# A change to a kernel

A Trainium2 kernel in raw Bass for eight cores. Each change is traced through the code before it is run; then its result is given, and at the end why.

## The inputs

From the reference program:

~~~python
kernel_name = 'mk_macaron_d1_jaxref_2048_62271c'
def setup_inputs(seed: int = 0):
    np.random.seed(seed)
    _w = jnp.asarray
    def _L0_attn_setup():
        import jax, jax.numpy as jnp
        import numpy as np
        B, T, D, H = (2, 2048, 2048, 16)
        HS = D // H
        key = jax.random.key(seed)
        ks = jax.random.split(key, 5)
        s = 0.02
        return {'x': jax.random.normal(ks[0], (B, T, D), dtype=jnp.float32), 'wq': jax.random.normal(ks[1], (D, D), dtype=jnp.float32) * s, 'wk': jax.random.normal(ks[2], (D, D), dtype=jnp.float32) * s, 'wv': jax.random.normal(ks[3], (D, D), dtype=jnp.float32) * s, 'wo': jax.random.normal(ks[4], (D, D), dtype=jnp.float32) * s}
    _L0_attn_in = _L0_attn_setup()
    def _L0_ffn_setup():
        import jax, jax.numpy as jnp
        import numpy as np
        Q_MAX = 127.0
        def _ste_round(x):
            return x + jax.lax.stop_gradient(jnp.round(x) - x)
        key = jax.random.key(seed)
        k1, k2 = jax.random.split(key)
        B, S, D_IN, D_OUT = (4, 4096, 2048, 2048)
        x = jax.random.normal(k1, (B, S, D_IN), dtype=jnp.float32)
        weight = jax.random.normal(k2, (D_OUT, D_IN), dtype=jnp.float32) / np.sqrt(D_IN)
        return {'x': x, 'weight': weight}
    _L0_ffn_in = _L0_ffn_setup()
    _d = {
        "L0_attn_x": _L0_attn_in["x"],
        "L0_attn_wq": _L0_attn_in["wq"],
        "L0_attn_wk": _L0_attn_in["wk"],
        "L0_attn_wv": _L0_attn_in["wv"],
        "L0_attn_wo": _L0_attn_in["wo"],
        "L0_ffn_weight": _L0_ffn_in["weight"],
    }
    _x0 = _d["L0_attn_x"]
    _d["L0_attn_x"] = jax.random.normal(jax.random.fold_in(jax.random.key(seed), 1), (4, 4096, 2048), dtype=_x0.dtype)
    del _x0
    return _d
~~~

## The kernel

This version passes the check below. Parts that the changes do not touch are left out, as marked.

~~~python
import numpy as np
import concourse.bass as bass
import concourse.mybir as mybir
from concourse.bass_utils import run_bass_kernel_spmd
from contextlib import ExitStack
F32 = mybir.dt.float32
BF16 = mybir.dt.bfloat16
I32 = mybir.dt.int32
AF = mybir.ActivationFunctionType
ALU = mybir.AluOpType
AX = mybir.AxisListType
D = 2048
T = 4096
NT = 32
NIC = 16
H = 16
NHG = H // 2
OWN = 16
EPS = 1e-5
SH = 256.5
WMEAN_INV = 1.0 / (D * D)
def own_tiles(j):
    return [t for t in range(NT) if (0 if (t % 4) in (0, 3) else 1) == j]
MAGIC = 12582912.0
UNITS = [u for t5 in range(8) for u in
         [("k", 0, t5), ("k", 1, t5)] + ([("q", 0, t5), ("q", 1, t5)] if t5 < 4 else [])
         + [("v", tc, t5) for tc in range(4)]]
NU = len(UNITS)
UIDX = {u: n for n, u in enumerate(UNITS)}
NORMED = [n for n, u in enumerate(UNITS) if u[0] != "v"]
NN = len(NORMED)
STEPS = [(qg, dc, side, k) for qg in range(4) for dc in range(2) for side in range(2) for k in range(4 * qg + 4)]
NS = len(STEPS)
FIRST = [s for s in range(NS) if s == 0 or STEPS[s][:2] != STEPS[s - 1][:2]]
NG = len(FIRST)
MASKS = [sum(STEPS[r][3] >= 4 * STEPS[r][0] for r in range(s)) for s in range(NS + 1)]
O_END = [4 * (t + 1) + 4 * max(0, t - 2) for t in range(OWN)]
F_END = [4 * min(t + 3, OWN) + 4 * (t + 1) for t in range(OWN)]
def unit_ends():
    ends, n = [], 0
    for u in range(NU):
        n += 8 if UNITS[u][0] == "v" else 16
        ends.append(n)
        n += u - 2 in NORMED
    return ends, n
UNIT_END, N_FILL = unit_ends()
GROUP_FILL = 8
def filled(s):
    g = sum(f <= s for f in FIRST)
    return GROUP_FILL * g + (N_FILL - GROUP_FILL * NG) * (s + 1) // NS
DONE_AT = [min(s for s in range(NS) if filled(s) >= UNIT_END[u]) for u in range(NU)]
def build():
    nc = bass.Bass("TRN2", target_bir_lowering=False)
    x0 = nc.dram_tensor("x0", [T, D], F32, kind="ExternalInput").ap()
    wqT = nc.dram_tensor("wqT", [D, D], F32, kind="ExternalInput").ap()
    wkT = nc.dram_tensor("wkT", [D, D], F32, kind="ExternalInput").ap()
    wvT = nc.dram_tensor("wvT", [D, D], F32, kind="ExternalInput").ap()
    woT = nc.dram_tensor("woT", [D, D], F32, kind="ExternalInput").ap()
    wfT = nc.dram_tensor("wfT", [D, D], F32, kind="ExternalInput").ap()
    ident_in = nc.dram_tensor("ident_in", [128, 128], F32, kind="ExternalInput").ap()
    maskd_in = nc.dram_tensor("maskd_in", [128, 128], F32, kind="ExternalInput").ap()
    msel_in = nc.dram_tensor("msel_in", [128, OWN], F32, kind="ExternalInput").ap()
    schs_in = nc.dram_tensor("schs_in", [128, 1], F32, kind="ExternalInput").ap()
    y_out = nc.dram_tensor("y_out", [OWN, 128, D], F32, kind="ExternalOutput").ap()
    s_y1own = nc.dram_tensor("s_y1own", [OWN, 128, D], F32, kind="Internal").ap()
    s_ylT = nc.dram_tensor("s_ylT", [NT, 128, NIC * 128], BF16, kind="Internal").ap()
    s_attn = nc.dram_tensor("s_attn", [OWN, 128, D], BF16, kind="Internal").ap()
    s_wq = nc.dram_tensor("s_wq", [NIC, 128, D], BF16, kind="Internal").ap()
    with ExitStack() as ctx:
        def sem(name):
            return ctx.enter_context(nc.semaphore(name))
        def sb(name, shape, dt=F32):
            return ctx.enter_context(nc.sbuf_tensor(name, shape, dt))
        def vec(name):
            return sb(name, [128, 1])
        l_const = sem("l_const")
        l_st = [sem(f"l_st{i}") for i in range(NIC)]
        l_x = [sem(f"l_x{i}") for i in range(5)]
        l_tr = [sem("l_tr0"), sem("l_tr1")]
        l_trx = [sem("l_trx0"), sem("l_trx1")]
        l_ylT = [sem("l_ylT0"), sem("l_ylT1")]
        l_y1st = [sem("l_y1st0"), sem("l_y1st1")]
        l_wqst = sem("l_wqst")
        l_str = [sem(f"l_str{i}") for i in range(3)]
        l_w = [sem("l_w0"), sem("l_w1")]
        l_atst = [sem(f"l_atst{i}") for i in range(4)]
        l_wo = sem("l_wo")
        l_wq = sem("l_wq")
        l_at = [sem("l_at0"), sem("l_at1")]
        l_y = [sem(f"l_y{i}") for i in range(5)]
        l_tr2 = [sem("l_tr2_0"), sem("l_tr2_1")]
        l_out = [sem(f"l_out{i}") for i in range(5)]
        c_v = sem("c_v")
        v_init = sem("v_init")
        v_wabs = sem("v_wabs")
        v_wsum = sem("v_wsum")
        v_wq = sem("v_wq")
        v_mean = sem("v_mean")
        v_r = sem("v_r")
        v_y1 = sem("v_y1")
        v_var2 = sem("v_var2")
        v_nb = sem("v_nb")
# ... lines 103 to 126 left out
        p_wsum = sem("p_wsum")
        p_ffn = sem("p_ffn")
        p_u = sem("p_u")
        p_nrm = sem("p_nrm")
# ... lines 131 to 160 left out
        def at(name, kb, shape, dt=F32):
            return nc.alloc_sbuf_tensor_at(name, shape, dt, offset=a0 + int(kb * 1024))
        wq = at("wq", 0, [128, NIC, D], BF16)
        stage = [at(f"stage{i}", 8 + 8 * i, [128, D]) for i in range(NIC)]
        xbuf = [at(f"xbuf{i}", 64 + 8 * i, [128, D]) for i in range(5)]
        xfirst = [at(f"xfirst{i}", 164 + 8 * i, [128, D]) for i in range(3)]
        y1b = [at(f"y1b{i}", 104 + 8 * i, [128, D]) for i in range(2)]
        y1ln = [at(f"y1ln{i}", 120 + 4 * i, [128, D], BF16) for i in range(2)]
        ylnT = [at(f"ylnT{i}", 128 + 4 * i, [128, NIC, 128], BF16) for i in range(2)]
        xmA = at("xmA", 136, [128, D])
        xqb = [at(f"xqb{i}", 144 + 4 * i, [128, D], BF16) for i in range(2)]
        xqTb = [at(f"xqTb{i}", kb, [128, NIC, 128], BF16) for i, kb in enumerate((152, 156, 192))]
        sqA = at("sqA", 160, [128, D], BF16)
        absA = at("absA", 188, [128, D], BF16)
        def x_of(t):
            return xfirst[t] if t < 3 else xbuf[t % 5]
        def xqT_of(t):
            return xqTb[2] if t == 2 else xqTb[t % 2]
        Kt = [at(f"Kt{i}", 97 * i, [128, 2, T], BF16) for i in range(2)]
        Vh = [at(f"Vh{i}", 97 * i + 16, [128, NT, 2, 129], BF16) for i in range(2)]
# ... lines 181 to 194 left out
        ps = ctx.enter_context(nc.psum_tensor("ps", [128, 4096], F32))
        def bank(i, n=512):
            return ps[:, i * 512:i * 512 + n]
        Sps = [bank(0), bank(1), bank(2)]
        obank = ps[:, 3 * 512:5 * 512].rearrange("p (b f) -> p b f", b=2)[:, :, 0:258].rearrange(
            "p b (l f) -> p b l f", l=2)
        nbank = bank(5)
        pbank = [bank(6), bank(7)]
        blk = ctx.enter_context(nc.Block())
        @blk.sync
        def _(y):
            def load_x(t):
                if t == 3:
                    y.wait_ge(v_wq, 12)
                if t >= 8:
                    y.wait_ge(v_y1, 4 * (t - 5) + 4)
                y.dma_start(x_of(t)[:, :], x0[t * 128:(t + 1) * 128, :]).then_inc(l_x[t % 5], 16)
            def trans_x(t):
                y.wait_ge(a_xq, t + 1)
                if t >= 3:
                    y.wait_ge(p_ffn, 4 * max(t - 2, 1) + 4)
                y.dma_start_transpose(out=xqT_of(t)[:, :, :], in_=xqb[t % 2][:, :]).then_inc(l_trx[t % 2], 16)
            def trans_y(t):
                b = t % 2
                y.wait_ge(a_yln, t + 1)
                if t >= 2:
                    y.wait_ge(l_ylT[b], 16 * (t // 2))
                y.dma_start_transpose(out=ylnT[b][:, :, :], in_=y1ln[b][:, :]).then_inc(l_tr[b], 16)
            def load_stream(m):
                t5 = m % 8
                if m < 8:
                    y.wait_ge(l_ylT[0], 16 * (2 * t5 + 2))
                    y.wait_ge(l_ylT[1], 16 * (2 * t5 + 2))
                if m == 1:
                    y.wait_ge(p_ffn, 4 * NT)
                    y.wait_ge(v_y1, 4 * NT)
                    y.wait_ge(l_wqst, 128)
                if m >= 3:
                    y.wait_ge(p_u, NU * ((m - 3) // 8) + UIDX[("v", 3, (m - 3) % 8)] + 1)
                y.dma_start(ylstr[m % 3].ap().rearrange("p q c n -> p q (c n)"),
                            s_ylT[4 * t5:4 * t5 + 4, :, :].rearrange("q p f -> p q f")).then_inc(l_str[m % 3], 16)
            for n in range(NIC):
                y.dma_start(stage[n][:, :], wfT[n * 128:(n + 1) * 128, :]).then_inc(l_st[n], 16)
                if n in (1, 4, 7):
                    load_x(n // 3)
            for t in range(3):
                trans_x(t)
            load_x(3)
            load_x(4)
            for t in range(2, NT):
                if t + 3 < NT:
                    load_x(t + 3)
                if t + 1 < NT:
                    trans_x(t + 1)
                if t == 2:
                    trans_y(0)
                trans_y(t - 1)
                if t >= 17 and t < 25:
                    c = slice((t - 17) * 2, (t - 17) * 2 + 2)
                    if t == 17:
                        y.wait_ge(v_wq, NIC)
                    y.dma_start(s_wq[c, :, :].rearrange("c p f -> p c f"), wq[:, c, :]).then_inc(l_wqst, 16)
                if t == 26:
                    load_stream(0)
            load_stream(1)
            trans_y(NT - 1)
            def store_attn(hg, qg):
                y.wait_ge(v_att, NG * hg + 2 * qg + 2)
                y.dma_start(s_attn[4 * qg:4 * qg + 4, :, hg * 256:(hg + 1) * 256].rearrange("t p d -> p t d"),
                            attn_sb[:, 4 * qg:4 * qg + 4, :]).then_inc(l_atst[qg], 16)
            def load_at(t):
                y.wait_ge(l_atst[t // 4], 16 * NHG)
                if t == 1:
                    for qg in range(4):
                        y.wait_ge(l_atst[qg], 16 * NHG)
                    y.wait_ge(p_pv, NS * NHG)
                if t >= 2:
                    y.wait_ge(p_c, O_END[t - 2])
                y.dma_start_transpose(out=atb[t % 2][:, :, :], in_=s_attn[t, :, :]).then_inc(l_at[t % 2], 16)
            def load_y(t):
                if t == 2:
                    y.wait_ge(p_pv, NS * NHG)
                if t >= 5:
                    y.wait_ge(l_out[t % 5], 16 * (t // 5))
                y.dma_start(ybuf[t % 5][:, :], s_y1own[t, :, :]).then_inc(l_y[t % 5], 16)
            def trans_xq(t):
                y.wait_ge(a_xq3, t + 1)
                if t >= 2:
                    y.wait_ge(p_c, F_END[t - 2])
                y.dma_start_transpose(out=xq2T[t % 2][:, :, :], in_=xq2b[t % 2][:, :]).then_inc(l_tr2[t % 2], 16)
            def store_out(t):
                y.wait_ge(v_c, F_END[t])
                y.dma_start(y_out[t, :, :], ybuf[t % 5][:, :]).then_inc(l_out[t % 5], 16)
            for m in range(2, 11):
                load_stream(m)
            for hg in range(NHG):
                m0 = 8 * (hg + 1)
                store_attn(hg, 0)
                if hg < NHG - 1:
                    load_stream(m0 + 3)
                    store_attn(hg, 1)
                    load_stream(m0 + 4)
                    load_stream(m0 + 5)
                    store_attn(hg, 2)
                    for m in range(m0 + 6, m0 + 11):
                        if m < 8 * NHG:
                            load_stream(m)
                    store_attn(hg, 3)
                if hg == NHG - 2:
                    y.wait_ge(p_u, NU * NHG)
                    y.wait_ge(p_nrm, NN * NHG)
                    for half in range(2):
                        y.dma_start(wq2[half][:, :, :], s_wq[half * 8:half * 8 + 8, :, :].rearrange("c p f -> p c f")
                                    ).then_inc(l_wq, 16)
                    y.wait_ge(l_y1st[0], 16 * (OWN // 2))
                    y.wait_ge(l_y1st[1], 16 * (OWN // 2))
                    load_y(0)
                    load_y(1)
            store_attn(NHG - 1, 1)
            load_at(0)
            store_attn(NHG - 1, 2)
            store_attn(NHG - 1, 3)
            load_y(2)
            load_at(1)
            for t in range(OWN):
                if t >= 1 and t + 2 < OWN:
                    load_y(t + 2)
                if t + 2 < OWN:
# ... lines 323 to 331 left out
        def _(g):
# ... lines 333 to 335 left out
            g.dma_start(st_schs[:, :], schs_in[:, :]).then_inc(l_const, 16)
            g.wait_ge(v_y1, 12)
            for hg in range(NHG):
                st = hg % 2
                if hg == 1:
                    g.wait_ge(p_ffn, 4 * NT)
                    g.wait_ge(v_y1, 4 * NT)
                    g.wait_ge(l_wqst, 128)
                if hg >= 2:
                    g.wait_ge(p_u, NU * (hg - 1))
                c0 = hg * 256
                for n, src in (("k", wkT), ("v", wvT), ("q", wqT)):
                    g.dma_start(wsl[st][n][:, :, :], src.rearrange("(c p) o -> p c o", p=128)[:, :, c0:c0 + 256]
                                ).then_inc(l_w[st], 16)
            g.wait_ge(p_u, NU * NHG)
            g.wait_ge(p_pv, NS * (NHG - 1))
            g.dma_start(u2[:, :, :], woT.rearrange("(c p) o -> p c o", p=128)).then_inc(l_wo, 16)
        @blk.tensor
        def _(e):
            e.wait_ge(l_const, 64)
            def ffn_chunk(t, oc):
                n = 4 * t + oc
                if oc == 0:
                    e.wait_ge(l_trx[t % 2], 16 * (t // 2 + 1))
                if n >= 8:
                    e.wait_ge(v_y1, n - 7)
                for ic in range(NIC):
                    mm = e.matmul(bank(n % 8), xqT_of(t)[:, ic, :], wq[:, ic, oc * 512:(oc + 1) * 512],
                                  start=(ic == 0), stop=(ic == NIC - 1))
                mm.then_inc(p_ffn, 1)
            e.wait_ge(v_init, 5)
            e.wait_ge(v_wsum, 1)
            e.matmul(bank(5, 1), ones_f[:, :], st_mx[:, :], start=True, stop=True).then_inc(p_wsum, 1)
            e.wait_ge(l_trx[0], 16)
            e.wait_ge(l_trx[1], 16)
            for ic in range(NIC):
                e.wait_ge(v_wq, ic + 1)
                for n in range(8):
                    mm = e.matmul(bank(n), xqT_of(n // 4)[:, ic, :], wq[:, ic, n % 4 * 512:(n % 4 + 1) * 512],
                                  start=(ic == 0), stop=(ic == NIC - 1))
                    if ic == NIC - 1:
                        mm.then_inc(p_ffn, 1)
            for t in range(2, NT):
                for oc in range(4):
                    ffn_chunk(t, oc)
            def projections(hg):
                st = hg % 2
                e.wait_ge(l_w[st], 48 * (hg // 2 + 1))
                for u, (kind, j, t5) in enumerate(UNITS):
                    n = NU * hg + u
                    m = 8 * hg + t5
                    if kind == "k" and j == 0:
                        e.wait_ge(l_str[m % 3], 16 * (m // 3 + 1))
                    if n >= 2:
                        e.wait_ge(v_ev, n - 1)
                    else:
                        e.wait_ge(v_y1, 4 * NT - 1 + n)
                    for ic in range(NIC):
                        if kind == "v":
                            mm = e.matmul(pbank[n % 2][:, 0:256], ylstr[m % 3][:, j, ic, :], wsl[st]["v"][:, ic, :],
                                          start=(ic == 0), stop=(ic == NIC - 1))
                        else:
                            mm = e.matmul(pbank[n % 2], wsl[st][kind][:, ic, j * 128:(j + 1) * 128],
                                          ylstr[m % 3][:, :, ic, :], start=(ic == 0), stop=(ic == NIC - 1))
                        if ic == NIC - 1:
                            mm.then_inc(p_u, 1)
                        if kind != "v" or ic % 2 == 1:
                            yield
                    if u - 2 in NORMED:
                        q = NN * hg + NORMED.index(u - 2)
                        e.wait_ge(a_nsq, q + 1)
                        if q == 0:
                            e.wait_ge(v_y1, 4 * NT)
                        else:
                            e.wait_ge(v_nmax, q)
                        e.matmul(nbank, ones_b[:, :], chsc[q % 2][:, :], start=True, stop=True).then_inc(p_nrm, 1)
                        yield
            def scores(g):
                hg, s = g // NS, g % NS
                qg, dc, side, k = STEPS[s]
                off = max(0, k - 4 * qg) * 128
                kcol = (16 * side + k) * 128
                e.wait_ge(v_ev, NU * hg + 1 + max(UIDX[("q", dc, qg)], UIDX[("k", dc, 4 * side + k // 4)]))
                if g >= 3:
                    e.wait_ge(a_exp, g - 2)
                e.matmul(Sps[g % 3][:, off:512], Kt[hg % 2][:, dc, kcol:kcol + 128],
                         Qt[hg % 2][:, dc, qg * 512 + off:qg * 512 + 512], start=True, stop=True).then_inc(p_s, 1)
            def values(g):
# ... lines 424 to 430 left out
                if k >= 4 * qg:
                    e.wait_ge(v_mask, MASKS[NS] * hg + MASKS[s] + 1)
                for li in range(max(0, k - 4 * qg), 4):
                    mm = e.matmul(obank[:, li // 2, li % 2, :], Pt[g % 4][:, li * 128:(li + 1) * 128],
                                  Vh[hg % 2][:, kt, dc, :], start=(s in FIRST and li % 2 == 0),
                                  stop=(side == 1 and k == 4 * qg + li), skip_group_check=True)
                mm.then_inc(p_pv, 1)
            for _ in projections(0):
# ... lines 439 to 441 left out
            for hg in range(NHG):
                fill = projections(hg + 1) if hg + 1 < NHG else iter(())
                for s in range(NS):
                    g = NS * hg + s
                    if g + 2 < NS * NHG:
                        scores(g + 2)
                    n_fill = filled(s) - (filled(s - 1) if s else 0)
                    for _ in range(n_fill - n_fill // 2):
                        next(fill, None)
# ... lines 451 to 458 left out
            def o_tile(t):
                nonlocal n_c
                e.wait_ge(l_at[t % 2], 16 * (t // 2 + 1))
                if t == 0:
                    e.wait_ge(l_wo, 16)
                for oc in range(4):
                    if n_c >= 8:
                        e.wait_ge(v_c, n_c - 7)
                    for ic in range(NIC):
                        mm = e.matmul(bank(n_c % 8), atb[t % 2][:, ic, :], u2[:, ic, oc * 512:(oc + 1) * 512],
                                      start=(ic == 0), stop=(ic == NIC - 1))
                    mm.then_inc(p_c, 1)
                    n_c += 1
            def f_tile(t):
                nonlocal n_c
                e.wait_ge(l_tr2[t % 2], 16 * (t // 2 + 1))
                if t == 0:
                    e.wait_ge(l_wq, 32)
                for oc in range(4):
                    if n_c >= 8:
                        e.wait_ge(v_c, n_c - 7)
                    for ic in range(NIC):
                        mm = e.matmul(bank(n_c % 8), xq2T[t % 2][:, ic, :],
                                      wq2[ic // 8][:, ic % 8, oc * 512:(oc + 1) * 512],
                                      start=(ic == 0), stop=(ic == NIC - 1))
                    mm.then_inc(p_c, 1)
# ... lines 485 to 493 left out
        def _(a):
            a.wait_ge(v_init, 5)
            def xm_of(t):
                a.wait_ge(v_mean, t + 1)
                if t >= 1:
                    a.wait_ge(a_xq, t)
                a.activation(out=negm[:, :], in_=mv[:, 0:1], func=AF.Copy, scale=-1.0).then_inc(a_negm, 1)
                a.wait_ge(a_negm, t + 1)
                a.activation(out=xmA[:, :], in_=x_of(t)[:, :], func=AF.Identity,
                             bias=negm[:, 0:1]).then_inc(a_xm, 1)
            def sig_of(t):
                if t >= 1:
                    a.wait_ge(v_r, t)
                a.activation(out=sig1[:, :], in_=mv[:, 1:2], func=AF.Sqrt, bias=st_eps[:, 0:1]).then_inc(a_sig, 1)
            def xq_of(t):
                a.wait_ge(v_r, t + 1)
                if t >= 2:
                    a.wait_ge(l_trx[t % 2], 16 * (t // 2))
                a.activation(out=xqb[t % 2][:, :], in_=xmA[:, :], func=AF.Copy, bias=-MAGIC).then_inc(a_xq, 1)
            def square_of(t):
                a.wait_ge(v_y1, 4 * t + 4)
                if t >= 1:
                    a.wait_ge(a_sq, t)
                a.activation(out=sqA[:, :], in_=y1b[t % 2][:, :], func=AF.Square,
                             accum_out=sq2[t % 2][:, :]).then_inc(a_sq, 1)
            def sig2_of(t):
                a.wait_ge(v_var2, t + 1)
                a.activation(out=sig2[:, :], in_=var2[:, :], func=AF.Sqrt, bias=st_eps[:, 0:1]).then_inc(a_sig2, 1)
            def yln_of(t):
                b = t % 2
                a.wait_ge(v_nb, t + 1)
                if t >= 2:
                    a.wait_ge(l_tr[b], 16 * (t // 2))
                a.activation(out=y1ln[b][:, :], in_=y1b[b][:, :], func=AF.Identity, scale=inv2[b][:, 0:1],
                             bias=nb2[b][:, 0:1]).then_inc(a_yln, 1)
            def store_y1(t):
                a.wait_ge(v_y1, 4 * t + 4)
                a.dma_start(s_y1own[t, :, :], y1b[t % 2][:, :]).then_inc(l_y1st[t % 2], 16)
            def store_ylT(t):
                a.wait_ge(l_tr[t % 2], 16 * (t // 2 + 1))
                a.dma_start(s_ylT[t, :, :], ylnT[t % 2].ap().rearrange("p c n -> p (c n)")).then_inc(l_ylT[t % 2], 16)
            for n in range(0, NIC, 2):
                a.wait_ge(l_st[n], 16)
                if n >= 2:
                    a.wait_ge(a_wabs, n // 2)
                a.activation(out=absA[:, :], in_=stage[n][:, :], func=AF.Abs,
                             accum_out=wabs[:, n:n + 1]).then_inc(a_wabs, 1)
                if n in (4, 8, 12):
                    a.wait_ge(l_x[n // 4 - 1], 16)
                    xm_of(n // 4 - 1)
                    sig_of(n // 4 - 1)
                if n in (6, 10, 14):
                    xq_of(n // 4 - 1)
            a.wait_ge(v_wsum, 2)
            for c in range(NIC):
                a.activation(out=stage[c][:, :], in_=stage[c][:, :], func=AF.Copy,
                             scale=wsc_inv[:, 0:1]).then_inc(a_z, 1)
            xm_of(3)
            sig_of(3)
            square_of(0)
            xq_of(3)
            sig2_of(0)
            yln_of(0)
            store_y1(0)
            for t in range(2, NT):
                square_of(t - 1)
                if t - 1 < OWN:
                    store_y1(t - 1)
                if t + 2 < NT:
                    xm_of(t + 2)
                    sig_of(t + 2)
                sig2_of(t - 1)
                yln_of(t - 1)
                if t + 2 < NT:
                    xq_of(t + 2)
                store_ylT(t - 2)
            square_of(NT - 1)
            sig2_of(NT - 1)
            yln_of(NT - 1)
            store_ylT(NT - 2)
            store_ylT(NT - 1)
            def square_norm(hg, i):
                u = NORMED[i]
                kind, j, t5 = UNITS[u]
                q = NN * hg + i
                a.wait_ge(v_ev, NU * hg + u + 1)
                if q >= 2:
                    a.wait_ge(p_nrm, q - 1)
                src = (Kt if kind == "k" else Qt)[hg % 2]
                a.activation(out=chsc[q % 2][:, :], in_=src[:, j, t5 * 512:(t5 + 1) * 512],
                             func=AF.Square).then_inc(a_nsq, 1)
            a.wait_ge(a_sq, NT)
            def exp_bias(hg):
                a.wait_ge(v_nprod, hg + 1)
                a.activation(out=root[:, :], in_=nprod[:, :], func=AF.Sqrt).then_inc(a_root, 1)
                a.wait_ge(a_root, hg + 1)
                a.activation(out=negc[hg % 2][:, :], in_=root[:, :], func=AF.Copy, scale=-1.0).then_inc(a_negc, 1)
            for i in range(NN):
                square_norm(0, i)
            exp_bias(0)
            a.wait_ge(l_tr[0], 16 * (NT // 2))
            a.wait_ge(l_tr[1], 16 * (NT // 2))
            for hg in range(NHG):
                i = 0
                a.wait_ge(a_negc, hg + 1)
                for s, (qg, dc, side, k) in enumerate(STEPS):
                    g = NS * hg + s
                    off = max(0, k - 4 * qg) * 128
                    a.wait_ge(p_s, g + 1)
                    if g >= 4:
                        a.wait_ge(p_pv, g - 3)
                    a.activation(out=Pt[g % 4][:, off:512], in_=Sps[g % 3][:, off:512], func=AF.Exp,
                                 bias=negc[hg % 2][:, dc:dc + 1]).then_inc(a_exp, 1)
                    while hg + 1 < NHG and i < NN and (DONE_AT[NORMED[i]] + 3 <= s or s == NS - 1):
                        square_norm(hg + 1, i)
                        i += 1
                    if hg + 1 < NHG and s == min(NS - 1, DONE_AT[NORMED[-1] + 2] + 3):
                        exp_bias(hg + 1)
            a.wait_ge(p_pv, NS * NHG)
# ... lines 613 to 628 left out
        def _(v):
            n_c = 0
            def seq(ins):
                nonlocal n_c
                n_c += 1
                ins.then_inc(c_v, 1)
                v.wait_ge(c_v, n_c)
# ... lines 636 to 641 left out
            def stats_of(t):
                x = x_of(t)
                v.wait_ge(l_x[t % 5], 16 * (t // 5 + 1))
                for q in range(4):
                    ins = v.bn_stats(bn6[:, q, :], x[:, q * 512:(q + 1) * 512])
                seq(ins)
                if t >= 1:
                    v.wait_ge(a_sig, t)
                v.bn_aggr(mv[:, :], bn6.ap().rearrange("p a b -> p (a b)")).then_inc(v_mean, 1)
            def absmax_of(t):
                v.wait_ge(a_xm, t + 1)
                seq(v.reduce_max(st_am[:, :], xmA[:, :], axis=AX.X, apply_absolute_value=True))
                v.wait_ge(a_sig, t + 1)
                seq(v.reciprocal(st_inv[:, :], sig1[:, :]))
                seq(v.tensor_scalar(out=st_a[:, :], in0=sig1[:, :], scalar1=1e-8, scalar2=st_am[:, 0:1],
                                    op0=ALU.mult, op1=ALU.max))
                seq(v.tensor_scalar(out=st_ra[:, :], in0=st_a[:, :], scalar1=1.0 / 127.0, scalar2=None,
                                    op0=ALU.mult))
                seq(v.reciprocal(st_g[:, :], st_ra[:, :]))
            def round_of(t):
                v.tensor_scalar(out=xmA[:, :], in0=xmA[:, :], scalar1=st_g[:, 0:1], scalar2=MAGIC,
                                op0=ALU.mult, op1=ALU.add).then_inc(v_r, 1)
            def scale_of(t):
                seq(v.scalar_tensor_tensor(out=st_stb[t % 4][:, :], in0=st_a[:, :], scalar=st_inv[:, 0:1],
                                           in1=wscB[:, :], op0=ALU.mult, op1=ALU.mult))
            def y1_of(t, oc):
                b = t % 2
                v.wait_ge(p_ffn, 4 * t + oc + 1)
                if oc == 0 and t >= 2:
                    if t - 2 < OWN:
                        v.wait_ge(l_y1st[b], 16 * (t // 2))
                    v.wait_ge(a_yln, t - 1)
                c = slice(oc * 512, (oc + 1) * 512)
                v.scalar_tensor_tensor(out=y1b[b][:, c], in0=bank((4 * t + oc) % 8), scalar=st_stb[t % 4][:, 0:1],
                                       in1=x_of(t)[:, c], op0=ALU.mult, op1=ALU.add,
                                       accum_out=sum4[b][:, oc:oc + 1]).then_inc(v_y1, 1)
            def mean2_of(t):
                b = t % 2
                v.wait_ge(v_y1, 4 * t + 4)
                if t >= 2:
                    v.wait_ge(a_yln, t - 1)
                seq(v.reduce_sum(cs2[b][:, :], sum4[b][:, :], axis=AX.X))
                seq(v.tensor_scalar(out=st_msq[:, :], in0=cs2[b][:, :], scalar1=cs2[b][:, 0:1],
                                    scalar2=1.0 / (D * D), op0=ALU.mult, op1=ALU.mult))
            def var2_of(t):
                v.wait_ge(a_sq, t + 1)
                v.scalar_tensor_tensor(out=var2[:, :], in0=sq2[t % 2][:, :], scalar=1.0 / D, in1=st_msq[:, :],
                                       op0=ALU.mult, op1=ALU.subtract).then_inc(v_var2, 1)
            def scale2_of(t):
                b = t % 2
                v.wait_ge(a_sig2, t + 1)
                seq(v.reciprocal(inv2[b][:, :], sig2[:, :]))
                v.tensor_scalar(out=nb2[b][:, :], in0=cs2[b][:, :], scalar1=inv2[b][:, 0:1], scalar2=-1.0 / D,
                                op0=ALU.mult, op1=ALU.mult).then_inc(v_nb, 1)
# ... lines 696 to 711 left out
            seq(v.tensor_scalar(out=wsc[:, :], in0=bank(5, 1), scalar1=WMEAN_INV, scalar2=1e-6,
                                op0=ALU.mult, op1=ALU.max))
            v.reciprocal(wsc_inv[:, :], wsc[:, :]).then_inc(v_wsum, 1)
            seq(v.tensor_scalar(out=wscB[:, :], in0=wsc[:, :], scalar1=0.5, scalar2=st_r127[:, 0:1],
# ... lines 716 to 718 left out
            for c in range(NIC):
                v.wait_ge(a_z, c + 1)
                seq(v.tensor_scalar(out=wq[:, c, :], in0=stage[c][:, :], scalar1=MAGIC, scalar2=MAGIC,
                                    op0=ALU.add, op1=ALU.subtract))
                v.tensor_scalar(out=wq[:, c, :], in0=wq[:, c, :], scalar1=1.0, scalar2=-1.0,
                                op0=ALU.min, op1=ALU.max).then_inc(v_wq, 1)
            stats_of(3)
            v.wait_ge(v_wq, NIC)
            for oc in range(4):
                y1_of(0, oc)
            mean2_of(0)
            absmax_of(3)
            round_of(3)
            scale_of(3)
            for oc in range(3):
                y1_of(1, oc)
            var2_of(0)
            scale2_of(0)
# ... lines 737 to 745 left out
                    absmax_of(t + 2)
                y1_of(t, 1)
                if t + 2 < NT:
                    round_of(t + 2)
                    scale_of(t + 2)
                y1_of(t, 2)
            y1_of(NT - 1, 3)
            mean2_of(NT - 1)
            var2_of(NT - 1)
            scale2_of(NT - 1)
            v.wait_ge(p_ffn, 4 * NT)
            v.wait_ge(l_wqst, 128)
            v.wait_ge(l_y1st[0], 16 * (OWN // 2))
            v.wait_ge(l_y1st[1], 16 * (OWN // 2))
            v.wait_ge(a_sq, NT)
            v.wait_ge(l_const, 64)
            seq(v.memset(Vh[0][:, :, :, 128:129], 1.0))
            def evacuate(hg, u):
                kind, j, t5 = UNITS[u]
                n = NU * hg + u
                v.wait_ge(p_u, n + 1)
                pb = pbank[n % 2]
                if kind == "k":
                    v.tensor_copy(Kt[hg % 2][:, j, t5 * 512:(t5 + 1) * 512], pb).then_inc(v_ev, 1)
                elif kind == "q":
                    v.tensor_scalar(out=Qt[hg % 2][:, j, t5 * 512:(t5 + 1) * 512], in0=pb,
                                    scalar1=st_schs[:, 0:1], scalar2=None, op0=ALU.mult).then_inc(v_ev, 1)
                else:
                    v.tensor_copy(Vh[hg % 2][:, 4 * t5 + j, :, 0:128],
                                  pb[:, 0:256].rearrange("p (h f) -> p h f", h=2)).then_inc(v_ev, 1)
            def norm_max(hg, i):
                kind, j, t5 = UNITS[NORMED[i]]
                v.wait_ge(p_nrm, NN * hg + i + 1)
                col = 8 * j + t5 if kind == "k" else 16 + 4 * j + t5
                v.reduce_max(nmx[:, col:col + 1], nbank, axis=AX.X).then_inc(v_nmax, 1)
            def norm_product(hg):
                v.wait_ge(v_nmax, NN * (hg + 1))
                v.reduce_max(kmax[:, :], nmx[:, 0:16].rearrange("p (h n) -> p h n", h=2), axis=AX.X)
                seq(v.reduce_max(qmax[:, :], nmx[:, 16:24].rearrange("p (h n) -> p h n", h=2), axis=AX.X))
                if hg >= 1:
                    v.wait_ge(a_negc, hg)
                v.tensor_mul(nprod[:, :], kmax[:, :], qmax[:, :]).then_inc(v_nprod, 1)
            def unit(hg, u):
                evacuate(hg, u)
                if u - 2 in NORMED:
                    norm_max(hg, NORMED.index(u - 2))
                    if u - 2 == NORMED[-1]:
                        norm_product(hg)
            def mask(g):
                hg, s = g // NS, g % NS
                qg, dc, side, k = STEPS[s]
                if k >= 4 * qg:
                    c0 = (k - 4 * qg) * 128
                    p = Pt[g % 4]
                    v.wait_ge(a_exp, g + 1)
                    if side == 0:
                        v.tensor_mul(p[:, c0:c0 + 128], p[:, c0:c0 + 128], maskd[:, :]).then_inc(v_mask, 1)
                    else:
                        v.tensor_scalar(out=p[:, c0:c0 + 128], in0=p[:, c0:c0 + 128], scalar1=msel[:, k:k + 1],
                                        scalar2=None, op0=ALU.mult).then_inc(v_mask, 1)
            def normalise(n):
                hg, s = n // NG, FIRST[n % NG]
                qg, dc = STEPS[s][:2]
                v.wait_ge(p_pv, NS * hg + (FIRST + [NS])[n % NG + 1])
                seq(v.reciprocal(rsum[:, :, :], obank[:, :, :, 128]))
                if hg >= 1 and dc == 0:
                    v.wait_ge(l_atst[qg], 16 * hg)
                v.tensor_tensor(attn_sb[:, 4 * qg:4 * qg + 4, dc * 128:(dc + 1) * 128].rearrange(
                                    "p (b l) f -> p b l f", b=2), obank[:, :, :, 0:128],
                                rsum.ap().unsqueeze(3).broadcast_to([128, 2, 2, 128]), op=ALU.mult).then_inc(v_att, 1)
            for u in range(NU):
                unit(0, u)
            v.wait_ge(l_tr[0], 16 * (NT // 2))
            v.wait_ge(l_tr[1], 16 * (NT // 2))
            seq(v.memset(Vh[1][:, :, :, 128:129], 1.0))
            for hg in range(NHG):
                u = 0
                for s in range(NS):
                    mask(NS * hg + s)
                    if s in FIRST and hg + s > 0:
                        normalise(NG * hg + FIRST.index(s) - 1)
                    while hg + 1 < NHG and u < NU and DONE_AT[u] < s:
                        unit(hg + 1, u)
                        u += 1
                while hg + 1 < NHG and u < NU:
                    unit(hg + 1, u)
                    u += 1
# ... lines 833 to 836 left out
            def o_chunks(t):
                nonlocal n_chunk
                yb = ybuf[t % 5]
                v.wait_ge(l_y[t % 5], 16 * (t // 5 + 1))
                for oc in range(4):
                    c = slice(oc * 512, (oc + 1) * 512)
                    v.wait_ge(p_c, n_chunk + 1)
                    n_chunk += 1
                    v.tensor_tensor(yb[:, c], bank((n_chunk - 1) % 8), yb[:, c], op=ALU.add).then_inc(v_c, 1)
                    v.wait_ge(v_c, n_chunk)
                    ins = v.bn_stats(bn6[:, oc, :], yb[:, c])
                seq(ins)
                if t >= 1:
                    v.wait_ge(a_sig3, t)
                seq(v.bn_aggr(mv[:, :], bn6.ap().rearrange("p a b -> p (a b)")))
                v.tensor_scalar(out=negm[:, :], in0=mv[:, 0:1], scalar1=-1.0, scalar2=None,
                                op0=ALU.mult).then_inc(v_mean3, 1)
            def quantise(t):
# ... lines 855 to 858 left out
                seq(v.tensor_scalar(out=st_a[:, :], in0=st_am[:, :], scalar1=st_inv[:, 0:1], scalar2=1e-8,
                                    op0=ALU.mult, op1=ALU.max))
                seq(v.reciprocal(st_ra[:, :], st_a[:, :]))
                seq(v.tensor_scalar(out=st_g[:, :], in0=st_ra[:, :], scalar1=127.0, scalar2=st_inv[:, 0:1],
# ... lines 863 to 866 left out
            def f_chunks(t):
                nonlocal n_chunk
                yb = ybuf[t % 5]
                for oc in range(4):
                    c = slice(oc * 512, (oc + 1) * 512)
                    v.wait_ge(p_c, n_chunk + 1)
                    n_chunk += 1
                    v.scalar_tensor_tensor(out=yb[:, c], in0=bank((n_chunk - 1) % 8), scalar=st_stb[t % 4][:, 0:1],
                                           in1=yb[:, c], op0=ALU.mult, op1=ALU.add).then_inc(v_c, 1)
# ... lines 876 to 881 left out
            f_chunks(OWN - 1)
    return nc
def host_inputs(x, wq, wk, wv, wo, wf):
    x = np.asarray(x, dtype=np.float32)
    wts = {n: np.ascontiguousarray(np.asarray(w, dtype=np.float32).T)
# ... lines 887 to 921 left out
~~~

## The check

Each version is built for the chip and then run in the instruction-level simulator with its race detector on. The run must end, and the outputs must be finite and agree with the reference within bounds. A version can fail by a data race, a semaphore race, a deadlock, NaN or inf, wrong values, a read of memory that it has not written, or a refusal by the build. The simulator fills memory that was never written with NaN and refuses most reads of bytes that still belong to an earlier tile.

## Change 1, to the kernel above

~~~diff
--- before.py
+++ after.py
@@ -22,6 +22,9 @@
 def own_tiles(j):
     return [t for t in range(NT) if (0 if (t % 4) in (0, 3) else 1) == j]
 MAGIC = 12582912.0
+ORDER = [t // 2 + OWN * (t % 2) for t in range(NT)]
+def is_own(t):
+    return ORDER[t] < OWN
 UNITS = [u for t5 in range(8) for u in
          [("k", 0, t5), ("k", 1, t5)] + ([("q", 0, t5), ("q", 1, t5)] if t5 < 4 else [])
          + [("v", tc, t5) for tc in range(4)]]
@@ -79,7 +82,7 @@
         l_tr = [sem("l_tr0"), sem("l_tr1")]
         l_trx = [sem("l_trx0"), sem("l_trx1")]
         l_ylT = [sem("l_ylT0"), sem("l_ylT1")]
-        l_y1st = [sem("l_y1st0"), sem("l_y1st1")]
+        l_y1st = sem("l_y1st")
         l_wqst = sem("l_wqst")
         l_str = [sem(f"l_str{i}") for i in range(3)]
         l_w = [sem("l_w0"), sem("l_w1")]
@@ -208,11 +211,11 @@
                     y.wait_ge(v_wq, 12)
                 if t >= 8:
                     y.wait_ge(v_y1, 4 * (t - 5) + 4)
-                y.dma_start(x_of(t)[:, :], x0[t * 128:(t + 1) * 128, :]).then_inc(l_x[t % 5], 16)
+                y.dma_start(x_of(t)[:, :], x0[ORDER[t] * 128:(ORDER[t] + 1) * 128, :]).then_inc(l_x[t % 5], 16)
             def trans_x(t):
                 y.wait_ge(a_xq, t + 1)
                 if t >= 3:
-                    y.wait_ge(p_ffn, 4 * max(t - 2, 1) + 4)
+                    y.wait_ge(p_ffn, 4 * (t - 2) + 4)
                 y.dma_start_transpose(out=xqT_of(t)[:, :, :], in_=xqb[t % 2][:, :]).then_inc(l_trx[t % 2], 16)
             def trans_y(t):
                 b = t % 2
@@ -223,8 +226,7 @@
             def load_stream(m):
                 t5 = m % 8
                 if m < 8:
-                    y.wait_ge(l_ylT[0], 16 * (2 * t5 + 2))
-                    y.wait_ge(l_ylT[1], 16 * (2 * t5 + 2))
+                    y.wait_ge(l_ylT[t5 // 4], 16 * (4 * (t5 % 4) + 4))
                 if m == 1:
                     y.wait_ge(p_ffn, 4 * NT)
                     y.wait_ge(v_y1, 4 * NT)
@@ -239,25 +241,40 @@
                     load_x(n // 3)
             for t in range(3):
                 trans_x(t)
-            load_x(3)
+            for c in range(0, NIC, 2):
+                if c == 10:
+                    load_x(3)
+                y.wait_ge(v_wq, c + 2)
+                y.dma_start(s_wq[c:c + 2, :, :].rearrange("c p f -> p c f"), wq[:, c:c + 2, :]).then_inc(l_wqst, 16)
             load_x(4)
+            def store_ylT(t):
+                y.wait_ge(l_tr[t % 2], 16 * (t // 2 + 1))
+                y.dma_start(s_ylT[ORDER[t], :, :], ylnT[t % 2].ap().rearrange("p c n -> p (c n)")).then_inc(l_ylT[t % 2], 16)
+            def store_y1(t):
+                y.wait_ge(v_y1, 4 * t + 4)
+                y.dma_start(s_y1own[ORDER[t], :, :], y1b[t % 2][:, :]).then_inc(l_y1st, 16)
+            store_y1(0)
             for t in range(2, NT):
                 if t + 3 < NT:
                     load_x(t + 3)
                 if t + 1 < NT:
                     trans_x(t + 1)
+                if is_own(t - 1):
+                    store_y1(t - 1)
                 if t == 2:
                     trans_y(0)
+                if t == 3:
+                    store_ylT(0)
+                if t >= 3:
+                    store_ylT(t - 2)
                 trans_y(t - 1)
-                if t >= 17 and t < 25:
-                    c = slice((t - 17) * 2, (t - 17) * 2 + 2)
-                    if t == 17:
-                        y.wait_ge(v_wq, NIC)
-                    y.dma_start(s_wq[c, :, :].rearrange("c p f -> p c f"), wq[:, c, :]).then_inc(l_wqst, 16)
                 if t == 26:
                     load_stream(0)
             load_stream(1)
+            load_stream(2)
+            store_ylT(NT - 2)
             trans_y(NT - 1)
+            store_ylT(NT - 1)
             def store_attn(hg, qg):
                 y.wait_ge(v_att, NG * hg + 2 * qg + 2)
                 y.dma_start(s_attn[4 * qg:4 * qg + 4, :, hg * 256:(hg + 1) * 256].rearrange("t p d -> p t d"),
@@ -285,7 +302,7 @@
             def store_out(t):
                 y.wait_ge(v_c, F_END[t])
                 y.dma_start(y_out[t, :, :], ybuf[t % 5][:, :]).then_inc(l_out[t % 5], 16)
-            for m in range(2, 11):
+            for m in range(3, 11):
                 load_stream(m)
             for hg in range(NHG):
                 m0 = 8 * (hg + 1)
@@ -306,8 +323,7 @@
                     for half in range(2):
                         y.dma_start(wq2[half][:, :, :], s_wq[half * 8:half * 8 + 8, :, :].rearrange("c p f -> p c f")
                                     ).then_inc(l_wq, 16)
-                    y.wait_ge(l_y1st[0], 16 * (OWN // 2))
-                    y.wait_ge(l_y1st[1], 16 * (OWN // 2))
+                    y.wait_ge(l_y1st, 16 * OWN)
                     load_y(0)
                     load_y(1)
             store_attn(NHG - 1, 1)
@@ -357,8 +373,7 @@
                 n = 4 * t + oc
                 if oc == 0:
                     e.wait_ge(l_trx[t % 2], 16 * (t // 2 + 1))
-                if n >= 8:
-                    e.wait_ge(v_y1, n - 7)
+                e.wait_ge(v_y1, n - 7)
                 for ic in range(NIC):
                     mm = e.matmul(bank(n % 8), xqT_of(t)[:, ic, :], wq[:, ic, oc * 512:(oc + 1) * 512],
                                   start=(ic == 0), stop=(ic == NIC - 1))
@@ -376,8 +391,10 @@
                     if ic == NIC - 1:
                         mm.then_inc(p_ffn, 1)
             for t in range(2, NT):
-                for oc in range(4):
-                    ffn_chunk(t, oc)
+                ffn_chunk(t, 0)
+                ffn_chunk(t, 1)
+                ffn_chunk(t, 2)
+                ffn_chunk(t, 3)
             def projections(hg):
                 st = hg % 2
                 e.wait_ge(l_w[st], 48 * (hg // 2 + 1))
@@ -388,8 +405,6 @@
                         e.wait_ge(l_str[m % 3], 16 * (m // 3 + 1))
                     if n >= 2:
                         e.wait_ge(v_ev, n - 1)
-                    else:
-                        e.wait_ge(v_y1, 4 * NT - 1 + n)
                     for ic in range(NIC):
                         if kind == "v":
                             mm = e.matmul(pbank[n % 2][:, 0:256], ylstr[m % 3][:, j, ic, :], wsl[st]["v"][:, ic, :],
@@ -526,12 +541,6 @@
                     a.wait_ge(l_tr[b], 16 * (t // 2))
                 a.activation(out=y1ln[b][:, :], in_=y1b[b][:, :], func=AF.Identity, scale=inv2[b][:, 0:1],
                              bias=nb2[b][:, 0:1]).then_inc(a_yln, 1)
-            def store_y1(t):
-                a.wait_ge(v_y1, 4 * t + 4)
-                a.dma_start(s_y1own[t, :, :], y1b[t % 2][:, :]).then_inc(l_y1st[t % 2], 16)
-            def store_ylT(t):
-                a.wait_ge(l_tr[t % 2], 16 * (t // 2 + 1))
-                a.dma_start(s_ylT[t, :, :], ylnT[t % 2].ap().rearrange("p c n -> p (c n)")).then_inc(l_ylT[t % 2], 16)
             for n in range(0, NIC, 2):
                 a.wait_ge(l_st[n], 16)
                 if n >= 2:
@@ -554,11 +563,8 @@
             xq_of(3)
             sig2_of(0)
             yln_of(0)
-            store_y1(0)
             for t in range(2, NT):
                 square_of(t - 1)
-                if t - 1 < OWN:
-                    store_y1(t - 1)
                 if t + 2 < NT:
                     xm_of(t + 2)
                     sig_of(t + 2)
@@ -566,12 +572,9 @@
                 yln_of(t - 1)
                 if t + 2 < NT:
                     xq_of(t + 2)
-                store_ylT(t - 2)
             square_of(NT - 1)
             sig2_of(NT - 1)
             yln_of(NT - 1)
-            store_ylT(NT - 2)
-            store_ylT(NT - 1)
             def square_norm(hg, i):
                 u = NORMED[i]
                 kind, j, t5 = UNITS[u]
@@ -668,8 +671,8 @@
                 b = t % 2
                 v.wait_ge(p_ffn, 4 * t + oc + 1)
                 if oc == 0 and t >= 2:
-                    if t - 2 < OWN:
-                        v.wait_ge(l_y1st[b], 16 * (t // 2))
+                    if is_own(t - 2):
+                        v.wait_ge(l_y1st, 16 * (t // 2))
                     v.wait_ge(a_yln, t - 1)
                 c = slice(oc * 512, (oc + 1) * 512)
                 v.scalar_tensor_tensor(out=y1b[b][:, c], in0=bank((4 * t + oc) % 8), scalar=st_stb[t % 4][:, 0:1],
@@ -755,8 +758,7 @@
             scale2_of(NT - 1)
             v.wait_ge(p_ffn, 4 * NT)
             v.wait_ge(l_wqst, 128)
-            v.wait_ge(l_y1st[0], 16 * (OWN // 2))
-            v.wait_ge(l_y1st[1], 16 * (OWN // 2))
+            v.wait_ge(l_y1st, 16 * OWN)
             v.wait_ge(a_sq, NT)
             v.wait_ge(l_const, 64)
             seq(v.memset(Vh[0][:, :, :, 128:129], 1.0))
~~~

### Trace

1. The diff, hunk by hunk.
- `ORDER`, `is_own`: position t holds tile t//2 + 16*(t%2); own means t even.
- `l_y1st` goes from two semaphores to one.
- `load_x` reads x0 by ORDER; `trans_x` drops a `max`.
- `load_stream`: the `l_ylT` wait for m < 8 names one parity.
- SP queue: the eight `s_wq` stores move up around `load_x(3)`; `store_ylT` and `store_y1` are defined and issued here; `load_stream(2)` moves before `trans_y(31)`.
- Later SP waits use the single `l_y1st`.
- PE: `if n >= 8` is dropped in `ffn_chunk`; the chunk loop is unrolled; in `projections` the `else: e.wait_ge(v_y1, 4 * NT - 1 + n)` goes (banks 6, 7).
- ACT loses its stores; Vector waits on the single `l_y1st` in `y1_of` and before phase two.

2. ORDER and the stores. t = 0, 1, 2, 31 give 0, 16, 1, 31. `store_y1` runs for t = 0 and then for even t-1 = 2..30: sixteen stores to rows 0..15, so `16 * OWN` = 256 is reached. All read `y1b[0]`. `y1_of(2, 0)` waits for 16, `y1_of(30, 0)` for 240. Can two stores share the semaphore in flight? `store_y1(2)` needs `v_y1` 12, which follows `y1_of(2, 0)` and its wait for the whole first store. Only one is in flight, so the counts are exact. `y1b[1]` is never stored, and `a_yln` guards its reuse.

3. `store_ylT` on SP. At t = 3 it issues 0 and 1, at t = 4 it issues 2, at t = 31 it issues 29; then 30 and 31 follow. `trans_y(2)` at t = 3 needs `l_ylT[0]` 16, from store 0 issued just before. `trans_y(3)` at t = 4 needs store 1, already issued. `trans_y(31)` needs `l_ylT[1]` 240, fifteen odd stores up to 29, issued at t = 31. Each store waits for its transpose, and each transpose for the previous store of that parity, so no semaphore has two DMAs in flight. No cycle here.

4. `load_stream` counts. t5 = 0 reads rows 0..3, positions 0, 2, 4, 6: `l_ylT[0]` at 64, which is 16*4. t5 = 3 needs all sixteen even stores, 256. t5 = 4 reads rows 16..19, positions 1, 3, 5, 7: `l_ylT[1]` at 64. t5 = 7 needs 256. The rows match the counts.

5. `load_stream(2)` ahead of `trans_y(31)`. It needs `l_ylT[0]` 192, stores 0..22, all issued by t = 24. It also comes after the waits of m = 1: `p_ffn` 128, `v_y1` 128, `l_wqst` 128. What it loses is the two waits of `trans_y(31)`, `a_yln` 32 and `l_ylT[1]` 240. The placement of `ylstr[2]` is in lines 181 to 194, left out, so its overlap with memory still live then (`sqA`, for instance) cannot be settled. Can m = 1 block for ever? `v_y1` 128 needs `a_yln` 30 at `y1_of(31, 0)`, and `yln_of(29)` needs `trans_y(27)`, issued long before. It does not block.

6. The moved `s_wq` stores. Each waits for `v_wq` c + 2 and reads chunks c and c + 1, which are final by then. Eight DMAs make 128, and only the total is waited on. `load_x(3)` at c = 10 waits for `v_wq` 12; `xbuf[3]` at 88 KB is `stage[10]`, consumed by then. Vector's `stats_of(3)` comes after all sixteen `v_wq`, so holding `load_x(4)` until 16 stops nothing. Next, `store_y1(0)` waits for `v_y1` 4: `y1_of(0, oc)` needs `p_ffn` and scales of tile 0, and stands after `stats_of(3)`, whose `load_x(3)` is already issued, and before `absmax_of(3)`. At t = 3 `store_y1(2)` waits for `v_y1` 12, after `trans_x(4)`; its loads and transposes have been issued. Part of Vector's main loop (lines 737 to 745) is left out; the printed waits show no cycle.

7. Small edits. For t = 3 the `trans_x` wait is 8 in both versions, and it grows by 4 per tile. `ffn_chunk` is called only from t = 2, so n is at least 8 and the dropped test was always true. The unrolled loop is the same four calls.

8. The removed wait in `projections`. Which data did it protect? Unit n writes `pbank[n % 2]`: n = 0 writes bank 6, n = 1 writes bank 7. The last FFN tile has n = 124..127, in banks 4, 5, 6, 7. Chunk 126 sits in bank 6 until `y1_of(31, 2)` reads it (the increment to `v_y1` 127), and chunk 127 in bank 7 until `y1_of(31, 3)` (128). The removed values, 4*32 - 1 + 0 = 127 and 128, are exactly those.

9. Does another wait replace it? PE's last wait in `ffn_chunk(31, 3)` is `v_y1` >= 120, which covers chunk 119. Then `projections(0)` waits for `l_w[0]` 48 and, at u = 0, `l_str[0]` 16.
- `l_w[0]`: GpSimd issues those loads after `v_y1` 12.
- `l_str[0]`: `load_stream(0)` is issued at t = 26 on SP. The SP waits before it reach `v_y1` 4*(29-5)+4 = 100 from `load_x(29)`, and `store_y1(24)` needs 100 too. At most `l_ylT[0]` 64 comes with it. Nothing near 127.
- `v_ev` is waited on only for n >= 2; the `v_y1` 4*NT wait for q = 0 stands in the u = 2 turn, before the `nbank` matmul, after banks 6 and 7 have been written by units 0 and 1.
The text between the FFN loop and `for _ in projections(0):` is definitions only; lines 424 to 430 sit inside `values` and 439 to 441 follow the start of that loop, so neither can stand before the first matmul of unit 0. The `m == 1` wait on `v_y1` 128 orders `l_str[1]`, first needed for t5 = 1, too late.

10. The consequence. Vector's `y1_of(31, 2)` starts after `p_ffn` 127, and PE can run chunk 127 and then unit 0's `start=True` matmul into bank 6 with no dependency on that read. Likewise unit 1 against `y1_of(31, 3)` in bank 7. The Trainium skill's PSUM page says that two engines touching one bank and quadrant together is a collision error and must be guarded by semaphore, by bank. On PE, matmuls start in program order, so the write follows chunk 127 immediately; Vector's place relative to it is unconstrained.

11. Weighing. The counts of the reordering, the single `l_y1st` and the SP stores close on printed lines; the `ylstr[2]` placement stays open. The unordered pair in banks 6 and 7 exists on every schedule, because no chain joins `v_y1` 127/128 to units 0 and 1. Wrong values could follow from an overwritten chunk, but the race is met first. The forecast is a data race in PSUM between the first projection matmuls and the last `y1_of` reads.

Verdict before the run: it fails with a data race (chance of passing: 4 in 100).

### Result

The version failed with a data race.

~~~text
PsumBankConflict: PSUM bank conflict (core 0): DVE READ(ps) and the earlier PE WRITE(ps) both use PSUM bank 6, partitions 0-31, and nothing orders them: the earlier instruction is PE instruction #2053 and engine DVE is only synchronized with PE instructions through #2033.
Prior Instruction I-3131 :  PE Matmult out=[dt.float32@ps_set+3072:[[4096, 128], [1, 512]]] in=[dt.bfloat16@ylstr0_94_set+384:[[8192, 128], [2048, 4], [1, 128]], dt.bfloat16@wk_sl0_88_set+768:[[4096, 128], [1, 128]]] start_tensor_calc=False stop_tensor_calc=False tile_size=(128, 128) tile_position=(0, 0) 
Current Instruction I-31623 : DVE TensorScalarPtr out=[dt.float32@y1b1_69_set+1024:[[2048, 128], [1, 512]], dt.float32@sum4_1_set+2:[[4, 128], [1, 1]]] in=[dt.float32@ps_set+3072:[[4096, 128], [1, 512]], dt.float32@st_stb3_set:[[1, 128], [1, 1]], dt.float32@xbuf1_61_set+1024:[[2048, 128], [1, 512]]] op0=AluOpType.mult reverse0=False op1=AluOpType.add reverse1=False apply_transpose=False is_tensor_scalar_addr=False is_scalar_tensor_tensor=True is_tensor_tensor_scan=False negate_second_output=False  update:S[v_y1]++1
~~~

## Trying a fix

Steps 8 to 10 found this fault: offset 3072 is bank 6, the PE matmul is unit 0 at ic 3 and the DVE read is `y1_of(31, 2)`. Only the removed `else` wait on `v_y1`, 127 then 128, ordered units 0 and 1 behind the last two reads.

~~~diff
--- before.py
+++ after.py
@@ -406,4 +406,6 @@
                     if n >= 2:
                         e.wait_ge(v_ev, n - 1)
+                    else:
+                        e.wait_ge(v_y1, 4 * NT - 1 + n)
                     for ic in range(NIC):
                         if kind == "v":
~~~

Unit 0 now waits for the read of bank 6 and unit 1 for the read of bank 7; later units follow `v_ev`. Both counts are reached without any projection, so no cycle arises, and the reordered stores stay. The open risk is `load_stream(2)`, now issued before the `a_yln` 32 wait: the place of `ylstr[2]` is left out, though likely in space freed by the waits at m = 1. A pass is expected. Chance of passing: 88 in 100.

The patched version passed the check.

The run confirms that restoring both waits cures the fault in the simulator, for bank 6 and for bank 7; the patched version was not run on a chip. It adds no more order than the two reads need and gives up only the overlap that the deletion allowed. The early `load_stream(2)` passed as well, but the forecast's "likely in space freed by the waits at m = 1" is a guess at left-out lines.

## Why change 1 failed

The Trainium skill's PSUM page gives the rule: two engines on one bank and quadrant need a semaphore between them. It says that overlapping accesses raise `PSUM_COLLISION` and colliding reads return wrong data; a late read would find the chunk overwritten. How often the two would meet on a chip was not measured.

The trace in hindsight. The forecast before the run was right. Step 9 decided it: it found no replacement for the removed wait. Its "reach `v_y1`" 100 undercounts: `trans_y(25)`, also before `load_stream(0)`, waits for `a_yln` 26, which follows `square_of(25)` and its `v_y1` 104. Its "At most `l_ylT[0]` 64" is false as well: `trans_y(24)`, issued on SP at t = 25, has already waited for `l_ylT[0]` 192. The conclusion, "Nothing near 127", still holds. Step 10's "immediately" skips the `l_w[0]` and `l_str[0]` waits that stand between chunk 127 and unit 0. The doubt of step 5, the `ylstr[2]` placement in left-out lines, is settled for the simulator: the patched version keeps that early load and passed. It also keeps the reordered stores and the single `l_y1st`.

To carry over. When a wait at a phase boundary is removed, list the PSUM banks that the new phase touches and check that a remaining wait orders its first access to each after the old phase's last access from another engine, read or write; waits on operand loads need not imply it.
